# A change to a kernel

A Trainium2 kernel in Tile. Each change is traced through the code before it is run; then its result is given, and at the end why.

## The inputs

From the reference program:

~~~python
kernel_name = 'mk_adj_preln_d2_adj_256_8f8e17'
def setup_inputs(seed: int = 0):
    np.random.seed(seed)
    _w = jnp.asarray
    def _rec_inputs():
        import jax
        import jax.numpy as jnp
        _gk = jax.random.key(seed)
        x = -0.0005207 + 1.001 * jax.random.normal(jax.random.fold_in(_gk, 1), (8, 2048, 256), jnp.float32)
        _w = (1.0 + jnp.arange(2048, dtype=jnp.float32)) ** -0.5
        _w = _w / _w.mean()
        _pij = jnp.clip(0.0078125 * _w[:, None] * _w[None, :], 0.0, 1.0)
        _a = jax.random.uniform(jax.random.fold_in(_gk, 2), (2048, 2048)) < _pij
        adj = _a.astype(jnp.int32)
        return x, adj
    x, adj = _rec_inputs()
    def _L0_gnn_setup():
        import jax, jax.numpy as jnp
        import numpy as np
        import math
        CHUNK = 256
        NUM_HEADS = 4
        EPS = 1e-05
        key = jax.random.key(seed)
        ks = jax.random.split(key, 12)
        B, N, F = (4, 2048, 256)
        x = jax.random.normal(ks[0], (B, N, F), dtype=jnp.float32)
        adj_matrix = jax.random.randint(ks[1], (N, N), 0, 2, dtype=jnp.int32)
        s = 1.0 / math.sqrt(F)
        Wq = jax.random.normal(ks[2], (F, F), dtype=jnp.float32) * s
        bq = jnp.zeros((F,), dtype=jnp.float32)
        Wk = jax.random.normal(ks[3], (F, F), dtype=jnp.float32) * s
        bk = jnp.zeros((F,), dtype=jnp.float32)
        Wv = jax.random.normal(ks[4], (F, F), dtype=jnp.float32) * s
        bv = jnp.zeros((F,), dtype=jnp.float32)
        Wo = jax.random.normal(ks[5], (F, F), dtype=jnp.float32) * s
        bo = jnp.zeros((F,), dtype=jnp.float32)
        gamma = jnp.ones((F,), dtype=jnp.float32)
        beta = jnp.zeros((F,), dtype=jnp.float32)
        return {'x': x, 'adj_matrix': adj_matrix, 'Wq': Wq, 'bq': bq, 'Wk': Wk, 'bk': bk, 'Wv': Wv, 'bv': bv, 'Wo': Wo, 'bo': bo, 'gamma': gamma, 'beta': beta}
    _L0_gnn_all = _L0_gnn_setup()
    _L0_gnn_in = {k: v for k, v in _L0_gnn_all.items() if k in ('Wq', 'bq', 'Wk', 'bk', 'Wv', 'bv', 'Wo', 'bo', 'gamma', 'beta', )}
    del _L0_gnn_all
    def _L1_gnn_setup():
        import jax, jax.numpy as jnp
        import numpy as np
        IN_F = 256
        OUT_F = 256
        ALPHA = 0.01
        NEG_INF = -1000000000.0
        key = jax.random.key(seed)
        k_inp, k_adj, k_W, k_a = jax.random.split(key, 4)
        inp = jax.random.normal(k_inp, (8, 2048, IN_F), dtype=jnp.float32)
        adj = jax.random.randint(k_adj, (2048, 2048), 0, 2, dtype=jnp.int32)
        gain = 1.414
        lim_W = gain * np.sqrt(6.0 / (IN_F + OUT_F))
        W = jax.random.uniform(k_W, (IN_F, OUT_F), minval=-lim_W, maxval=lim_W, dtype=jnp.float32)
        lim_a = gain * np.sqrt(6.0 / (2 * OUT_F + 1))
        a = jax.random.uniform(k_a, (2 * OUT_F, 1), minval=-lim_a, maxval=lim_a, dtype=jnp.float32)
        return {'inp': inp, 'adj': adj, 'W': W, 'a': a}
    _L1_gnn_all = _L1_gnn_setup()
    _L1_gnn_in = {k: v for k, v in _L1_gnn_all.items() if k in ('W', 'a', )}
    del _L1_gnn_all
    return {
        "x": x,
        "adj": adj,
        "L0_gnn_Wq": _L0_gnn_in["Wq"],
        "L0_gnn_bq": _L0_gnn_in["bq"],
        "L0_gnn_Wk": _L0_gnn_in["Wk"],
        "L0_gnn_bk": _L0_gnn_in["bk"],
        "L0_gnn_Wv": _L0_gnn_in["Wv"],
        "L0_gnn_bv": _L0_gnn_in["bv"],
        "L0_gnn_Wo": _L0_gnn_in["Wo"],
        "L0_gnn_bo": _L0_gnn_in["bo"],
        "L0_gnn_gamma": _L0_gnn_in["gamma"],
        "L0_gnn_beta": _L0_gnn_in["beta"],
        "L1_gnn_W": _L1_gnn_in["W"],
        "L1_gnn_a": _L1_gnn_in["a"],
    }
~~~

## The kernel

This version passes the check below.

~~~python
from contextlib import ExitStack
import concourse.bass as bass
import concourse.tile as tile
from concourse import mybir
from concourse.masks import make_identity
from concourse._compat import with_exitstack
F32 = mybir.dt.float32
BF16 = mybir.dt.bfloat16
I32 = mybir.dt.int32
I8 = mybir.dt.int8
AF = mybir.ActivationFunctionType
ALU = mybir.AluOpType
AX = mybir.AxisListType
PSUM = bass.MemoryType.PSUM
P = 128
EPS = 1e-5
HEADS = 4
CHUNK = 256
CLIP = 10.0
SLOPE = 0.01
SHIFT = 30.0
@with_exitstack
def gnn_two_layers(
    ctx: ExitStack,
    tc: tile.TileContext,
    x: bass.AP,
    adj: bass.AP,
    wq: bass.AP,
    bq: bass.AP,
    wk: bass.AP,
    bk: bass.AP,
    wv: bass.AP,
    bv: bass.AP,
    wo: bass.AP,
    bo: bass.AP,
    gamma: bass.AP,
    beta: bass.AP,
    w1: bass.AP,
    a1: bass.AP,
    out: bass.AP,
):
    nc = tc.nc
    B, N, F = x.shape
    FC = F // P
    DH = F // HEADS
    NP = HEADS // 2
    NT = N // P
    NB = 512
    TB = NB // P
    NNB = N // NB
    NCH = N // CHUNK
    KT = CHUNK // P
    SC = float(DH) ** 0.5
    assert F == 256 and DH == 64 and N % NB == 0 and KT == 2
    const = ctx.enter_context(tc.tile_pool(name="const", bufs=1))
    xpool = ctx.enter_context(tc.tile_pool(name="xpool", bufs=2))
    small = ctx.enter_context(tc.tile_pool(name="small", bufs=4))
    ps = ctx.enter_context(tc.tile_pool(name="ps", bufs=2, space=PSUM))
    def ps_s():
        return ps.tile([P, 2, 512], F32, tag="s", name="ps_s")
    def ps_m():
        return ps.tile([P, 512], F32, tag="m", name="ps_m", bufs=4)
    nc.scalar.preload_act_table_set("natural_log_exp_and_others")
    work = ctx.enter_context(tc.tile_pool(name="work", bufs=2, reuse_waits="tile"))
    ident = const.tile([P, P], F32, name="ident")
    make_identity(nc, ident)
    ident_b = const.tile([P, P], BF16, name="ident_b")
    nc.vector.tensor_copy(ident_b, ident)
    neghalf = const.tile([P, TB], F32, name="neghalf")
    nc.gpsimd.memset(neghalf, -0.5)
    negshift = const.tile([P, 1], F32, name="negshift")
    nc.gpsimd.memset(negshift, -SHIFT)
    ones = const.tile([P, DH], F32, name="ones")
    nc.gpsimd.memset(ones, 1.0)
    wqT = const.tile([P, FC, F], F32, name="wqT")
    wkT = const.tile([P, FC, F], F32, name="wkT")
    wvT = const.tile([P, FC, F], F32, name="wvT")
    woT = const.tile([P, FC, F], F32, name="woT")
    w1s = const.tile([P, FC, F + 2], F32, name="w1s")
    bounds = [const.tile([P, NT, NB], I8, name=f"bound{nb}") for nb in range(NNB)]
    lone = const.tile([P, NT], F32, name="lone")
    missing = const.tile([P, NT, 2], F32, name="missing")
    g = const.tile([P, NT, F + 1], F32, name="g")
    nc.gpsimd.memset(g[:, :, F:F + 1], 1.0)
    def row(src):
        return bass.AP(tensor=src.tensor, offset=src.offset, ap=[[0, P], [1, F]])
    def row_bcast(src, name):
        t = const.tile([P, F], F32, name=name)
        nc.sync.dma_start(t, row(src))
        return t
    def column(src, name):
        t = const.tile([P, FC], F32, name=name)
        nc.sync.dma_start(t, src.rearrange("(c p) -> p c", p=P))
        return t
    def load_x(b, nb, tag, bufs):
        t = xpool.tile([P, TB, F], F32, tag=tag, name=tag, bufs=bufs)
        nc.sync.dma_start(t, x[b, nb * NB:(nb + 1) * NB, :].rearrange("(t p) f -> p t f", p=P))
        return t
    def hn_tile(name="hn"):
        return work.tile([P, 2, F], F32, tag="hn", name=name, bufs=5)
    def first(piece):
        piece.first = True
        return piece
    def load_weight(w):
        raw = hn_tile("raw")
        nc.sync.dma_start(raw, w.rearrange("(c p) f -> p c f", p=P))
        return raw
    def turn_weight(raw, wT):
        pt = ps_m()
        for di in range(FC):
            for do in range(FC):
                k = di * FC + do
                nc.tensor.transpose(pt[:, k * P:(k + 1) * P], raw[:, do, di * P:(di + 1) * P], ident)
        nc.vector.tensor_copy(wT.rearrange("p c f -> p (c f)"), pt)
    HALF = N // 2
    def load_rows(t, half):
        rows = xpool.tile([P, HALF], I32, tag="x", name="rows", bufs=NNB)
        nc.sync.dma_start(rows, adj[t * P:(t + 1) * P, half * HALF:(half + 1) * HALF])
        return rows
    def missing_of(rows, t, half):
        z = work.tile([P, HALF], BF16, tag="hn", name="z", bufs=5)
        nc.vector.tensor_scalar(
            z, rows, 0.0, 0.0, op0=ALU.is_equal, op1=ALU.add, accum_out=missing[:, t, half:half + 1]
        )
        return z
    def turn_missing(z):
        pt = ps.tile([P, 8, P], BF16, tag="m", name="ps_z", bufs=4)
        for k in range(8):
            nc.tensor.transpose(pt[:, k, :], z[:, k * P:(k + 1) * P], ident_b)
        return pt
    def keep_bounds(pt, t, half):
        nc.scalar.activation(
            bounds[t // TB][:, half * 8:(half + 1) * 8, (t % TB) * P:(t % TB + 1) * P], pt, AF.Copy,
            scale=-2.0 * CLIP * SC, bias=CLIP * SC,
        )
    def find_lone():
        nc.vector.tensor_reduce(lone, missing, AX.X, ALU.add)
        nc.vector.tensor_scalar(lone, lone, float(N), None, op0=ALU.is_equal)
    def adjacency(t0):
        got = {}
        parts = [(t0 + i, half) for i in range(TB) for half in range(2)]
        def load(i):
            got[i] = load_rows(*parts[i])
        def find(i):
            got[i] = missing_of(got[i], *parts[i])
        def turn(i):
            got[i] = turn_missing(got[i])
        def keep(i):
            keep_bounds(got.pop(i), *parts[i])
        todo = {}
        for i in range(len(parts)):
            for at, piece in ((2 * i - 4, load), (2 * i, find), (2 * i, turn)):
                todo.setdefault(at, []).append(lambda piece=piece, i=i: piece(i))
            todo.setdefault(2 * i + 1, []).append(first(lambda i=i: keep(i)))
        return todo
    def norm_stats(t4, mv, tiles):
        for t in tiles:
            stats = small.tile([P, 6], F32, tag="stats", name="stats")
            nc.vector.bn_stats(stats, t4[:, t, :])
            nc.vector.bn_aggr(mv[:, t, :], stats)
    def norm_power(mv, rn):
        ve = small.tile([P, TB], F32, tag="ve", name="ve", bufs=2)
        nc.vector.tensor_scalar_add(ve, mv[:, :, 1], EPS)
        nc.gpsimd.tensor_tensor(rn[:, 0, :], ve, neghalf, op=ALU.pow)
    def norm_shift(mv, rn):
        nc.vector.scalar_tensor_tensor(
            rn[:, 1, :], mv[:, :, 0], -1.0, rn[:, 0, :], op0=ALU.mult, op1=ALU.mult
        )
    def norm_tiles(tag, bufs):
        mv = small.tile([P, TB, 2], F32, tag="mv", name="mv")
        rn = small.tile([P, 2, TB], F32, tag=tag, name=tag, bufs=bufs)
        return mv, rn
    def normed(t4, rn, t2):
        hn = hn_tile()
        for i in range(2):
            t = 2 * t2 + i
            nc.scalar.activation(
                hn[:, i, :], t4[:, t, :], AF.Relu, bias=rn[:, 1, t:t + 1], scale=rn[:, 0, t:t + 1]
            )
        return hn
    def transposed(hns, c):
        pt = ps_m()
        for t in range(TB):
            nc.tensor.transpose(pt[:, t * P:(t + 1) * P], hns[t // 2][:, t % 2, c * P:(c + 1) * P], ident)
        return pt
    class Projection:
        def __init__(self, b):
            self.b = b
            self.q = self.k = self.v = None
            self.x, self.mv, self.rn, self.hns, self.hT = {}, {}, {}, {}, {}
        def load(self, nb):
            self.x[nb] = load_x(self.b, nb, "xp", 2)
        def stats(self, nb, tiles):
            if tiles[0] == 0:
                self.mv[nb], self.rn[nb] = norm_tiles("krn", 2 * NNB)
            norm_stats(self.x[nb], self.mv[nb], tiles)
            if tiles[-1] == TB - 1:
                norm_power(self.mv[nb], self.rn[nb])
        def shift(self, nb):
            norm_shift(self.mv[nb], self.rn[nb])
        def norm(self, nb, t2):
            self.hns.setdefault(nb, []).append(normed(self.x[nb], self.rn[nb], t2))
        def turn(self, nb, c):
            if c == 0:
                self.hT[nb] = work.tile([P, FC, NB], F32, tag="hT", name="hT")
            pt = transposed(self.hns[nb], c)
            if c == 0:
                nc.vector.tensor_copy(self.hT[nb][:, 0, :], pt)
            else:
                nc.scalar.activation(self.hT[nb][:, 1, :], pt, AF.Copy)
        def tiles(self):
            self.q = [work.tile([P, N], F32, tag=f"q{i}", name=f"q{i}", bufs=1) for i in range(NP)]
            self.k = [work.tile([P, N], F32, tag=f"k{i}", name=f"k{i}", bufs=1) for i in range(NP)]
        def qk(self, nb):
            cols = slice(nb * NB, (nb + 1) * NB)
            for w, b_c, dst in ((wqT, bq_c, self.q), (wkT, bk_c, self.k)):
                for do in range(FC):
                    pp = ps_m()
                    for di in range(FC):
                        nc.tensor.matmul(
                            pp, w[:, di, do * P:(do + 1) * P], self.hT[nb][:, di, :],
                            start=di == 0, stop=di == FC - 1,
                        )
                    nc.scalar.activation(dst[do][:, cols], pp, AF.Identity, bias=b_c[:, do:do + 1])
        def values(self, nb):
            if self.v is None:
                self.v = work.tile([P, NT, F], F32, tag="v", name="v", bufs=1)
            for t2 in range(TB // 2):
                pp = ps_m()
                for i in range(2):
                    t = 2 * t2 + i
                    for di in range(FC):
                        nc.tensor.matmul(
                            pp[:, i * F:(i + 1) * F], self.hT[nb][:, di, t * P:(t + 1) * P], wvT[:, di, :],
                            start=di == 0, stop=di == FC - 1,
                        )
                t0 = nb * TB + 2 * t2
                nc.vector.tensor_tensor(
                    self.v[:, t0:t0 + 2, :], pp.rearrange("p (i f) -> p i f", i=2),
                    bv_r[:, None, :].to_broadcast([P, 2, F]), op=ALU.add,
                )
    class Attention:
        STEPS = [(nb, p, j) for nb in range(NNB) for p in range(NP) for j in range(NCH)]
        def __init__(self, proj):
            self.q, self.k, self.v = proj.q, proj.k, proj.v
            self.es, self.both, self.num, self.rz, self.ctxT = {}, {}, {}, {}, {}
        def front(self, n):
            nb, p, j = self.STEPS[n]
            ss = []
            for kt in range(KT):
                mt = j * KT + kt
                s = ps_s()
                for i in range(2):
                    nc.tensor.matmul(
                        s[:, i, :], self.k[p][i * DH:(i + 1) * DH, mt * P:(mt + 1) * P],
                        self.q[p][i * DH:(i + 1) * DH, nb * NB:(nb + 1) * NB], start=True, stop=True,
                    )
                ss.append(s)
            es = self.es[n] = []
            for kt in range(KT):
                mt = j * KT + kt
                e = work.tile([P, 2, NB], F32, tag="e", name="e", bufs=6)
                nc.vector.scalar_tensor_tensor(
                    e, ss[kt], -CLIP * SC, bounds[nb][:, mt, :][:, None, :].to_broadcast([P, 2, NB]),
                    op0=ALU.max, op1=ALU.min,
                )
                nc.scalar.activation(e, e, AF.Exp, scale=1.0 / SC)
                es.append(e)
            both = self.both[n] = work.tile([P, 2, NB], F32, tag="both", name="both")
            nc.gpsimd.tensor_tensor(both, es[0], es[1], op=ALU.add)
        def back(self, n):
            nb, p, j = self.STEPS[n]
            es, both = self.es.pop(n), self.both.pop(n)
            num = self.num[n] = ps_m()
            for kt in range(KT):
                for i in range(2):
                    h = 2 * p + i
                    nc.tensor.matmul(
                        num[i * DH:(i + 1) * DH, :], self.v[:, j * KT + kt, h * DH:(h + 1) * DH],
                        es[kt][:, i, :], start=kt == 0, stop=kt == KT - 1,
                    )
            total = ps_m()
            for i in range(2):
                nc.tensor.matmul(total[i * DH:(i + 1) * DH, :], ones, both[:, i, :], start=True, stop=True)
            rz = self.rz[n] = work.tile([P, NB], F32, tag="rz", name="rz", bufs=3)
            nc.scalar.activation(rz, total, AF.Ln)
            nc.scalar.activation(rz, rz, AF.Exp, scale=-1.0)
        def close(self, n):
            nb, p, j = self.STEPS[n]
            num, rz = self.num.pop(n), self.rz.pop(n)
            if (p, j) == (0, 0):
                self.ctxT[nb] = work.tile([P, NP, NB], F32, tag="ctx", name="ctxT")
            dst = self.ctxT[nb][:, p, :]
            if j == 0:
                nc.vector.tensor_tensor(dst, num, rz, op=ALU.mult)
            else:
                nc.vector.tensor_tensor(rz, num, rz, op=ALU.mult)
                nc.gpsimd.tensor_tensor(dst, dst, rz, op=ALU.add)
    class Between:
        def __init__(self, nb, proj, attention, sd, sums):
            self.nb, self.proj, self.attention, self.sd, self.sums = nb, proj, attention, sd, sums
            self.hn0, self.pp, self.hns = {}, {}, []
        def load(self):
            self.x4 = load_x(self.proj.b, self.nb, "x", NNB)
        def residual(self, t2):
            self.hn0[t2] = normed(self.x4, self.proj.rn[self.nb], t2)
        def output(self, t2):
            ctxT = self.attention.ctxT[self.nb]
            pp = self.pp[t2] = ps_m()
            for i in range(2):
                t = 2 * t2 + i
                for c in range(FC):
                    nc.tensor.matmul(
                        pp[:, i * F:(i + 1) * F], ctxT[:, c, t * P:(t + 1) * P], woT[:, c, :],
                        start=c == 0, stop=c == FC - 1,
                    )
        def take(self, t2):
            if t2 == 0:
                self.o4 = work.tile([P, TB, F], F32, tag="o4", name="o4", bufs=1)
                self.mv, self.rn = norm_tiles("rn", 4)
            nc.vector.tensor_tensor(
                self.o4[:, 2 * t2:2 * t2 + 2, :], self.pp[t2].rearrange("p (i f) -> p i f", i=2),
                self.hn0[t2], op=ALU.add,
            )
        def bias(self):
            nc.vector.tensor_tensor(
                self.o4, self.o4, bo_r[:, None, :].to_broadcast([P, TB, F]), op=ALU.add
            )
        def stats(self, tiles):
            norm_stats(self.o4, self.mv, tiles)
            if tiles[-1] == TB - 1:
                norm_power(self.mv, self.rn)
        def shift(self):
            norm_shift(self.mv, self.rn)
        def scaled(self):
            for t in range(TB):
                o = self.o4[:, t, :]
                nc.scalar.activation(
                    o, o, AF.Identity, bias=self.rn[:, 1, t:t + 1], scale=self.rn[:, 0, t:t + 1]
                )
        def gamma(self):
            nc.vector.tensor_tensor(
                self.o4, self.o4, gamma_r[:, None, :].to_broadcast([P, TB, F]), op=ALU.mult
            )
        def beta(self):
            nc.vector.tensor_tensor(
                self.o4, self.o4, beta_r[:, None, :].to_broadcast([P, TB, F]), op=ALU.add
            )
        def add(self):
            nc.gpsimd.tensor_tensor(self.x4, self.x4, self.o4, op=ALU.add)
        def stats1(self, tiles):
            if tiles[0] == 0:
                self.mv1, self.rn1 = norm_tiles("rn", 4)
            norm_stats(self.x4, self.mv1, tiles)
            if tiles[-1] == TB - 1:
                norm_power(self.mv1, self.rn1)
        def shift1(self):
            norm_shift(self.mv1, self.rn1)
        def norm1(self, t2):
            self.hns.append(normed(self.x4, self.rn1, t2))
        def turn1(self, c):
            self.pt = transposed(self.hns, c)
        def keep1(self, c):
            if c == 0:
                self.hT = work.tile([P, FC, NB], F32, tag="hT", name="hT")
            nc.scalar.activation(
                self.hT[:, c, :], self.pt, AF.Copy, accum_out=self.sums[:, self.nb, c:c + 1]
            )
        def values(self, t):
            pp = self.pp[t] = ps_m()
            for di in range(FC):
                nc.tensor.matmul(
                    pp[:, 0:F + 2], self.hT[:, di, t * P:(t + 1) * P], w1s[:, di, :],
                    start=di == 0, stop=di == FC - 1,
                )
        def keep(self, t):
            pp = self.pp[t]
            at = self.nb * TB + t
            nc.scalar.activation(g[:, at, 0:F], pp[:, 0:F], AF.Copy)
            nc.vector.tensor_copy(self.sd[:, :, at], pp[:, F:F + 2])
        def beside(self):
            return {
                0: [self.load],
                2: [lambda: self.residual(0), lambda: self.output(0)],
                3: [lambda: self.take(0), lambda: self.residual(1), lambda: self.output(1)],
                4: [lambda: self.take(1)],
                5: [self.bias],
                6: [lambda: self.stats(range(0, 2))],
                7: [lambda: self.stats(range(2, 4))],
                8: [self.shift, self.scaled],
                9: [self.gamma],
                10: [self.beta, self.add],
                11: [lambda: self.stats1(range(0, 2))],
                12: [lambda: self.stats1(range(2, 4))],
                13: [self.shift1, lambda: self.norm1(0), lambda: self.norm1(1)],
                14: [lambda: self.turn1(0)],
                15: [lambda: self.keep1(0), lambda: self.turn1(1)],
                16: [lambda: self.keep1(1), lambda: self.values(0)],
                17: [lambda: self.keep(0), lambda: self.values(1)],
                18: [lambda: self.keep(1), lambda: self.values(2)],
                19: [lambda: self.keep(2), lambda: self.values(3)],
                20: [lambda: self.keep(3)],
            }
    class Layer1:
        def __init__(self, b, xs, sd, sums):
            self.b, self.xs, self.sd, self.sums = b, xs, sd, sums
            self.src = {}
        def mean(self):
            hsum = small.tile([P, FC], F32, tag="hsum", name="hsum", bufs=1)
            nc.vector.tensor_reduce(hsum, self.sums.rearrange("p n c -> p c n"), AX.X, ALU.add)
            pm = ps_m()[:, 0:F]
            for c in range(FC):
                nc.tensor.matmul(
                    pm, hsum[:, c:c + 1].to_broadcast([P, P]), w1s[:, c, 0:F], start=c == 0, stop=c == FC - 1
                )
            self.average = work.tile([P, F], F32, tag="mean", name="mean", bufs=1)
            nc.scalar.activation(self.average, pm, AF.Relu, scale=1.0 / N)
        def targets(self):
            self.cd = small.tile([P, 2, NT], F32, tag="cd", name="cd", bufs=2)
            nc.scalar.activation(self.cd[:, 0, :], self.sd[:, 1, :], AF.Exp)
            nc.scalar.activation(self.cd[:, 1, :], self.sd[:, 1, :], AF.Exp, scale=SLOPE, bias=negshift)
        def sources(self, nb):
            pt = ps_m() if nb < 2 or nb % 2 else ps_s()[:, 0, :]
            for i in range(TB):
                t = TB * nb + i
                nc.tensor.transpose(
                    pt[:, i * P:(i + 1) * P], self.sd[:, 0, t:t + 1].to_broadcast([P, P]), ident
                )
            self.src[nb] = work.tile([P, NB], F32, tag="hn", name="src", bufs=5)
            nc.scalar.activation(self.src[nb], pt, AF.Exp, scale=1.0 - SLOPE, bias=negshift)
        def weights(self, nb, j2):
            w = work.tile([P, 2, NB], F32, tag="e", name="w", bufs=6)
            for i in range(2):
                j = 2 * j2 + i
                nc.vector.tensor_scalar(
                    w[:, i, :], self.src[nb], self.cd[:, 0, j:j + 1], self.cd[:, 1, j:j + 1],
                    op0=ALU.mult, op1=ALU.max,
                )
            nc.vector.scalar_tensor_tensor(
                w, bounds[nb][:, 2 * j2:2 * j2 + 2, :], 0.0, w, op0=ALU.is_gt, op1=ALU.mult
            )
            return w
        def accumulators(self, nb):
            if nb % 2 == 0:
                return [a[:, i, :] for a in (ps_s(), ps_s()) for i in range(2)]
            return [ps_m() for _ in range(TB)]
        def products(self, accs, w, j2):
            for i in range(2):
                j = 2 * j2 + i
                for t in range(TB):
                    nc.tensor.matmul(
                        accs[t][:, 0:F + 1], w[:, i, t * P:(t + 1) * P], g[:, j, :],
                        start=j == 0, stop=j == NT - 1,
                    )
        def finish(self, nb, accs):
            x4 = self.xs[nb]
            for t in range(TB):
                acc = accs[t]
                rz = small.tile([P, 1], F32, tag="rz1", name="rz1")
                nc.vector.tensor_scalar(rz, acc[:, F:F + 1], 1e-37, None, op0=ALU.max)
                nc.vector.reciprocal(rz, rz)
                r = work.tile([P, F], F32, tag="r", name="r")
                nc.scalar.activation(r, acc[:, 0:F], AF.Relu, scale=rz)
                nc.vector.scalar_tensor_tensor(
                    r, self.average, lone[:, nb * TB + t:nb * TB + t + 1], r, op0=ALU.mult, op1=ALU.add
                )
                nc.gpsimd.tensor_tensor(x4[:, t, :], x4[:, t, :], r, op=ALU.add)
            nc.sync.dma_start(out[self.b, nb * NB:(nb + 1) * NB, :].rearrange("(t p) f -> p t f", p=P), x4)
    E = mybir.EngineType
    ctx.enter_context(tc.manual_schedule(engines={E.PE, E.DVE, E.Activation, E.Pool}))
    STEPS = len(Attention.STEPS)
    PER = STEPS // NNB
    proj = Projection(0)
    raws = {}
    proj.load(0)
    for name, w in (("q", wq), ("k", wk), ("v", wv)):
        raws[name] = load_weight(w)
    bq_c = column(bq, "bq_c")
    bk_c = column(bk, "bk_c")
    bv_r = row_bcast(bv, "bv_r")
    proj.load(1)
    nearest = [(t, half) for t in range(TB) for half in range(2)]
    rows = {i: load_rows(*nearest[i]) for i in range(4)}
    proj.stats(0, range(TB))
    for name, wT in (("q", wqT), ("k", wkT), ("v", wvT)):
        turn_weight(raws[name], wT)
    proj.shift(0)
    proj.norm(0, 0)
    proj.norm(0, 1)
    proj.turn(0, 0)
    proj.turn(0, 1)
    proj.tiles()
    bo_r = row_bcast(bo, "bo_r")
    gamma_r = row_bcast(gamma, "gamma_r")
    beta_r = row_bcast(beta, "beta_r")
    for nb in range(NNB):
        if nb + 1 < NNB:
            proj.stats(nb + 1, range(TB))
            proj.shift(nb + 1)
            proj.norm(nb + 1, 0)
            proj.norm(nb + 1, 1)
        for i in (2 * nb, 2 * nb + 1):
            pt = turn_missing(missing_of(rows.pop(i), *nearest[i]))
            keep_bounds(pt, *nearest[i])
            if i + 4 < len(nearest):
                rows[i + 4] = load_rows(*nearest[i + 4])
        proj.qk(nb)
        if nb + 1 < NNB:
            proj.turn(nb + 1, 0)
            proj.turn(nb + 1, 1)
        if nb + 2 < NNB:
            proj.load(nb + 2)
        proj.values(nb)
    def layer1_weight():
        nc.sync.dma_start(w1s[:, :, 0:F], w1.rearrange("(c p) f -> p c f", p=P))
    def layer1_vector(i):
        a_r = work.tile([P, F], F32, tag="r", name="a_r")
        nc.sync.dma_start(a_r, row(a1[i * F:(i + 1) * F, 0]))
        prod = hn_tile("prod")
        for c in range(FC):
            nc.vector.scalar_tensor_tensor(
                prod[:, c, :], w1s[:, c, 0:F], 1.0, a_r, op0=ALU.mult, op1=ALU.mult,
                accum_out=w1s[:, c, F + i:F + i + 1],
            )
    once = {
        1: [lambda: raws.update(o=load_weight(wo)), layer1_weight],
        4: [lambda: turn_weight(raws["o"], woT)],
        5: [lambda: layer1_vector(0)],
        6: [lambda: layer1_vector(1)],
        NNB * PER - PER: [find_lone],
    }
    for nb in range(1, NNB):
        for at, pieces in adjacency(nb * TB).items():
            once.setdefault(max((nb - 1) * PER + at, 0), []).extend(pieces)
    for piece in once.pop(0):
        piece()
    att = Attention(proj)
    att.front(0)
    for b in range(B):
        sd = small.tile([P, 2, NT], F32, tag="sd", name="sd", bufs=2)
        sums = small.tile([P, NNB, FC], F32, tag="sums", name="sums", bufs=2)
        blocks = [Between(nb, proj, att, sd, sums) for nb in range(NNB)]
        last = blocks[NNB - 1]
        ahead = Projection(b + 1) if b + 1 < B else None
        todo = {}
        def at(n, *pieces):
            todo.setdefault(n, []).extend(pieces)
        for nb in range(NNB - 1):
            for n, pieces in blocks[nb].beside().items():
                at((nb + 1) * PER + n, *pieces)
        if b == 0:
            for n, pieces in once.items():
                at(n, *pieces)
        at(STEPS - 6, last.load)
        at(STEPS, lambda: last.residual(0), lambda: last.residual(1))
        if ahead:
            for nb in range(NNB):
                start = 2 + PER * nb - (nb > 0)
                if nb == 0:
                    ahead.load(0)
                else:
                    at(start - 8, lambda nb=nb: ahead.load(nb))
                at(start, lambda nb=nb: ahead.stats(nb, range(0, 2)))
                at(start + 1, lambda nb=nb: ahead.stats(nb, range(2, 4)))
                at(start + 2, lambda nb=nb: ahead.shift(nb))
            at(STEPS - 11, lambda: ahead.load(0))
            at(STEPS - 10, lambda: ahead.load(1))
            at(STEPS - 5, lambda: ahead.norm(0, 0))
            at(STEPS - 4, lambda: ahead.norm(0, 1))
            at(STEPS - 3, lambda: ahead.turn(0, 0))
            at(STEPS - 2, lambda: ahead.turn(0, 1))
        for n in range(1, STEPS + 1):
            pieces = todo.pop(n, [])
            for piece in pieces:
                if hasattr(piece, "first"):
                    piece()
            if n < STEPS:
                att.front(n)
            att.back(n - 1)
            if n >= 2:
                att.close(n - 2)
            for piece in pieces:
                if not hasattr(piece, "first"):
                    piece()
        late = [piece for n in sorted(todo) for piece in todo[n]]
        def some(k):
            for _ in range(min(k, len(late))):
                late.pop(0)()
        att.close(STEPS - 1)
        if ahead:
            ahead.norm(1, 0)
            ahead.norm(1, 1)
            ahead.tiles()
            some(2)
            ahead.qk(0)
        some(2)
        last.output(0)
        last.output(1)
        last.take(0)
        last.take(1)
        last.bias()
        last.stats(range(TB))
        some(2)
        if ahead:
            ahead.load(2)
            ahead.turn(1, 0)
            ahead.turn(1, 1)
            ahead.values(0)
        last.shift()
        last.scaled()
        last.gamma()
        last.beta()
        last.add()
        some(len(late))
        if ahead:
            ahead.norm(2, 0)
            ahead.norm(2, 1)
            ahead.load(3)
            ahead.qk(1)
        last.stats1(range(TB))
        last.shift1()
        if ahead:
            ahead.turn(2, 0)
            ahead.turn(2, 1)
            ahead.values(1)
        last.norm1(0)
        last.norm1(1)
        if ahead:
            ahead.norm(3, 0)
            ahead.norm(3, 1)
            ahead.qk(2)
        last.turn1(0)
        last.keep1(0)
        last.turn1(1)
        last.keep1(1)
        if ahead:
            ahead.values(2)
            ahead.turn(3, 0)
            ahead.turn(3, 1)
        for t in range(TB):
            last.values(t)
            last.keep(t)
        one = Layer1(b, [blk.x4 for blk in blocks], sd, sums)
        if ahead:
            ahead.qk(3)
        one.targets()
        one.sources(0)
        one.sources(1)
        if ahead:
            ahead.values(3)
        one.mean()
        pieces = [(nb, j2) for nb in range(NNB) for j2 in range(NT // 2)]
        ws, accs, done = {}, {}, None
        for i in range(2):
            ws[i] = one.weights(*pieces[i])
        for i, (nb, j2) in enumerate(pieces):
            if i + 2 < len(pieces):
                ws[i + 2] = one.weights(*pieces[i + 2])
            if j2 == 0:
                accs[nb] = one.accumulators(nb)
            if j2 == 2 and nb + 1 < NNB and nb + 1 not in one.src:
                one.sources(nb + 1)
            one.products(accs[nb], ws.pop(i), j2)
            if j2 == 1 and nb > 0:
                one.finish(nb - 1, accs.pop(nb - 1))
            if ahead and i == len(pieces) - 3:
                proj = ahead
                att = Attention(proj)
                att.front(0)
        one.finish(NNB - 1, accs.pop(NNB - 1))
_INS = [
    "x", "adj", "L0_gnn_Wq", "L0_gnn_bq", "L0_gnn_Wk", "L0_gnn_bk", "L0_gnn_Wv", "L0_gnn_bv",
    "L0_gnn_Wo", "L0_gnn_bo", "L0_gnn_gamma", "L0_gnn_beta", "L1_gnn_W", "L1_gnn_a",
]
def kernel(**inputs):
    import numpy as _np
    import concourse.bacc as _bacc
    import concourse.tile as _tile
    from concourse import mybir as _mybir
    from concourse.bass_utils import run_bass_kernel_spmd as _run
    nc = _bacc.Bacc("TRN2", target_bir_lowering=False, num_devices=1)
    arrays, args = {}, []
    for name in _INS:
        a = _np.ascontiguousarray(inputs[name])
        arrays[f"in_{name}_dram"] = a
        args.append(nc.dram_tensor(f"in_{name}_dram", a.shape, _mybir.dt.from_np(a.dtype), kind="ExternalInput").ap())
    shape = tuple(arrays["in_x_dram"].shape)
    args.append(nc.dram_tensor("out_0_dram", shape, F32, kind="ExternalOutput").ap())
    with _tile.TileContext(nc) as tc:
        gnn_two_layers(tc, *args)
    r = _run(nc, [arrays], core_ids=[0])
    return r.results[0]["out_0_dram"]
~~~

## The check

Each version is built for the chip and then run in the instruction-level simulator with its race detector on. The run must end, and the outputs must be finite and agree with the reference within bounds. A version can fail by a data race, a semaphore race, a deadlock, NaN or inf, wrong values, a read of memory that it has not written, or a refusal by the build. The simulator fills memory that was never written with NaN and refuses most reads of bytes that still belong to an earlier tile. Tile gives a tile its slot at its first write; tiles of one tag take their slots in the order in which the code first writes them, while other ready work may be reordered; a deadlock over slots is found when the kernel is built. The race detector takes semaphore waits and drains, with what follows from them, as order. Queue order serves between TensorE's matmuls and transposes, except in the row-tile case below; on another engine it does not order a compute instruction's write after an earlier compute instruction's read, whatever the distance. It also counts as data races, when nothing orders them, two engines on one PSUM bank and 32-partition quadrant, reads included; two matmuls from different row tiles of one tiling mode into one bank and quadrant; and two Pool instructions in which different Q7 cores both read or both write the same 16 partitions, the cores being counted from each operand's start partition. A wait on an engine's compute instruction covers its earlier compute instructions. Most reads of SBUF or PSUM bytes last written under another tensor's name are refused, padding included.

## Change 1, to the kernel above

~~~diff
--- before.py
+++ after.py
@@ -58,8 +58,17 @@
     ps = ctx.enter_context(tc.tile_pool(name="ps", bufs=2, space=PSUM))
     def ps_s():
         return ps.tile([P, 2, 512], F32, tag="s", name="ps_s")
+    def ps_n():
+        return ps.tile([P, 512], F32, tag="n", name="ps_n")
+    def ps_t():
+        return ps.tile([P, 512], F32, tag="t", name="ps_t")
+    turn_about = [False, 0]
     def ps_m():
-        return ps.tile([P, 512], F32, tag="m", name="ps_m", bufs=4)
+        if turn_about[0]:
+            turn_about[1] += 1
+            if turn_about[1] % 2:
+                return ps_n()
+        return ps_t()
     nc.scalar.preload_act_table_set("natural_log_exp_and_others")
     work = ctx.enter_context(tc.tile_pool(name="work", bufs=2, reuse_waits="tile"))
     ident = const.tile([P, P], F32, name="ident")
@@ -124,7 +133,7 @@
         )
         return z
     def turn_missing(z):
-        pt = ps.tile([P, 8, P], BF16, tag="m", name="ps_z", bufs=4)
+        pt = ps.tile([P, 8, P], BF16, tag="t", name="ps_z")
         for k in range(8):
             nc.tensor.transpose(pt[:, k, :], z[:, k * P:(k + 1) * P], ident_b)
         return pt
@@ -243,59 +252,118 @@
         STEPS = [(nb, p, j) for nb in range(NNB) for p in range(NP) for j in range(NCH)]
         def __init__(self, proj):
             self.q, self.k, self.v = proj.q, proj.k, proj.v
-            self.es, self.both, self.num, self.rz, self.ctxT = {}, {}, {}, {}, {}
-        def front(self, n):
+            self.s, self.e, self.both, self.num, self.total, self.rz, self.ctxT = ({} for _ in range(7))
+        def logits(self, n, i, kt):
             nb, p, j = self.STEPS[n]
-            ss = []
-            for kt in range(KT):
-                mt = j * KT + kt
-                s = ps_s()
+            rows = slice(i * DH, (i + 1) * DH)
+            for c in range(2):
+                at = (j * KT + kt) * P + c * DH
+                nc.tensor.matmul(
+                    self.s[n][i][c * DH:(c + 1) * DH, kt, :], self.k[p][rows, at:at + DH],
+                    self.q[p][rows, nb * NB:(nb + 1) * NB], start=True, stop=True,
+                )
+        def values(self, n, half, kt, start=False, stop=False):
+            nb, p, j = self.STEPS[n]
+            rows = slice(half * DH, (half + 1) * DH)
+            for i in range(2):
+                h = 2 * p + i
+                nc.tensor.matmul(
+                    self.num[n][i * DH:(i + 1) * DH, :], self.v[rows, j * KT + kt, h * DH:(h + 1) * DH],
+                    self.e[n][rows, i * KT + kt, :], start=start, stop=stop,
+                )
+        def sums(self, n, half, start=False, stop=False):
+            rows = slice(half * DH, (half + 1) * DH)
+            for i in range(2):
+                nc.tensor.matmul(
+                    self.total[n][i * DH:(i + 1) * DH, :], ones[rows, :], self.both[n][rows, i, :],
+                    start=start, stop=stop,
+                )
+        def products(self, n, m):
+            if n is not None:
+                self.s[n] = [ps_s() for _ in range(2)]
+            if m is not None:
+                self.num[m] = ps_n()
+            if n is not None and m is not None:
+                self.logits(n, 0, 0)
+                self.values(m, 1, 0, start=True)
+                self.logits(n, 0, 1)
+                self.values(m, 1, 1)
+                self.total[m] = ps_t()
+                self.sums(m, 0, start=True)
+                self.logits(n, 1, 0)
+                self.values(m, 0, 0)
+                self.logits(n, 1, 1)
+                self.values(m, 0, 1, stop=True)
+                self.sums(m, 1, stop=True)
+            elif n is not None:
+                for kt in range(KT):
+                    for i in range(2):
+                        self.logits(n, i, kt)
+            elif m is not None:
+                nb, p, j = self.STEPS[m]
+                for kt in range(KT):
+                    for i in range(2):
+                        h = 2 * p + i
+                        nc.tensor.matmul(
+                            self.num[m][i * DH:(i + 1) * DH, :],
+                            self.v[:, j * KT + kt, h * DH:(h + 1) * DH], self.e[m][:, i * KT + kt, :],
+                            start=kt == 0, stop=kt == KT - 1,
+                        )
+                self.total[m] = ps_t()
                 for i in range(2):
                     nc.tensor.matmul(
-                        s[:, i, :], self.k[p][i * DH:(i + 1) * DH, mt * P:(mt + 1) * P],
-                        self.q[p][i * DH:(i + 1) * DH, nb * NB:(nb + 1) * NB], start=True, stop=True,
+                        self.total[m][i * DH:(i + 1) * DH, :], ones, self.both[m][:, i, :],
+                        start=True, stop=True,
                     )
-                ss.append(s)
-            es = self.es[n] = []
-            for kt in range(KT):
-                mt = j * KT + kt
-                e = work.tile([P, 2, NB], F32, tag="e", name="e", bufs=6)
-                nc.vector.scalar_tensor_tensor(
-                    e, ss[kt], -CLIP * SC, bounds[nb][:, mt, :][:, None, :].to_broadcast([P, 2, NB]),
-                    op0=ALU.max, op1=ALU.min,
-                )
-                nc.scalar.activation(e, e, AF.Exp, scale=1.0 / SC)
-                es.append(e)
-            both = self.both[n] = work.tile([P, 2, NB], F32, tag="both", name="both")
-            nc.gpsimd.tensor_tensor(both, es[0], es[1], op=ALU.add)
-        def back(self, n):
+        def exponentials(self, n, i):
             nb, p, j = self.STEPS[n]
-            es, both = self.es.pop(n), self.both.pop(n)
-            num = self.num[n] = ps_m()
-            for kt in range(KT):
-                for i in range(2):
-                    h = 2 * p + i
-                    nc.tensor.matmul(
-                        num[i * DH:(i + 1) * DH, :], self.v[:, j * KT + kt, h * DH:(h + 1) * DH],
-                        es[kt][:, i, :], start=kt == 0, stop=kt == KT - 1,
-                    )
-            total = ps_m()
-            for i in range(2):
-                nc.tensor.matmul(total[i * DH:(i + 1) * DH, :], ones, both[:, i, :], start=True, stop=True)
+            if i == 0:
+                self.e[n] = work.tile([P, 2 * KT, NB], F32, tag="e", name="e", bufs=3)
+            e = self.e[n][:, i * KT:(i + 1) * KT, :]
+            nc.vector.scalar_tensor_tensor(
+                e, self.s[n][i], -CLIP * SC, bounds[nb][:, j * KT:(j + 1) * KT, :], op0=ALU.max, op1=ALU.min
+            )
+            nc.scalar.activation(e, e, AF.Exp, scale=1.0 / SC)
+        def add(self, n):
+            self.both[n] = work.tile([P, 2, NB], F32, tag="both", name="both")
+            e = self.e[n].rearrange("p (i k) q -> p k i q", k=KT)
+            nc.gpsimd.tensor_tensor(self.both[n], e[:, 0], e[:, 1], op=ALU.add)
+        def invert(self, n):
             rz = self.rz[n] = work.tile([P, NB], F32, tag="rz", name="rz", bufs=3)
-            nc.scalar.activation(rz, total, AF.Ln)
+            nc.scalar.activation(rz, self.total.pop(n), AF.Ln)
             nc.scalar.activation(rz, rz, AF.Exp, scale=-1.0)
-        def close(self, n):
+            del self.e[n], self.both[n]
+        def scale(self, n):
             nb, p, j = self.STEPS[n]
-            num, rz = self.num.pop(n), self.rz.pop(n)
+            num, rz = self.num.pop(n), self.rz[n]
             if (p, j) == (0, 0):
                 self.ctxT[nb] = work.tile([P, NP, NB], F32, tag="ctx", name="ctxT")
-            dst = self.ctxT[nb][:, p, :]
-            if j == 0:
-                nc.vector.tensor_tensor(dst, num, rz, op=ALU.mult)
-            else:
-                nc.vector.tensor_tensor(rz, num, rz, op=ALU.mult)
+            dst = self.ctxT[nb][:, p, :] if j == 0 else rz
+            nc.vector.tensor_tensor(dst, num, rz, op=ALU.mult)
+        def gather(self, n):
+            nb, p, j = self.STEPS[n]
+            rz = self.rz.pop(n)
+            if j > 0:
+                dst = self.ctxT[nb][:, p, :]
                 nc.gpsimd.tensor_tensor(dst, dst, rz, op=ALU.add)
+        def period(self, n):
+            steps = len(self.STEPS)
+            front = n if n < steps else None
+            back = n - 2 if 0 <= n - 2 < steps else None
+            close = n - 3 if 0 <= n - 3 < steps else None
+            self.products(front, back)
+            if close is not None:
+                self.scale(close)
+            if front is not None:
+                self.exponentials(front, 0)
+            if 0 <= n - 1 < steps:
+                self.add(n - 1)
+            if back is not None:
+                self.invert(back)
+            if front is not None:
+                self.exponentials(front, 1)
+            if close is not None:
+                self.gather(close)
     class Between:
         def __init__(self, nb, proj, attention, sd, sums):
             self.nb, self.proj, self.attention, self.sd, self.sums = nb, proj, attention, sd, sums
@@ -344,7 +412,7 @@
             )
         def beta(self):
             nc.vector.tensor_tensor(
-                self.o4, self.o4, beta_r[:, None, :].to_broadcast([P, TB, F]), op=ALU.add
+                self.x4, self.x4, beta_r[:, None, :].to_broadcast([P, TB, F]), op=ALU.add
             )
         def add(self):
             nc.gpsimd.tensor_tensor(self.x4, self.x4, self.o4, op=ALU.add)
@@ -381,25 +449,24 @@
         def beside(self):
             return {
                 0: [self.load],
-                2: [lambda: self.residual(0), lambda: self.output(0)],
-                3: [lambda: self.take(0), lambda: self.residual(1), lambda: self.output(1)],
-                4: [lambda: self.take(1)],
-                5: [self.bias],
-                6: [lambda: self.stats(range(0, 2))],
-                7: [lambda: self.stats(range(2, 4))],
-                8: [self.shift, self.scaled],
-                9: [self.gamma],
-                10: [self.beta, self.add],
+                3: [lambda: self.residual(0), lambda: self.output(0)],
+                4: [first(lambda: self.take(0)), lambda: self.residual(1), lambda: self.output(1)],
+                5: [first(lambda: self.take(1))],
+                6: [self.bias],
+                7: [lambda: self.stats(range(0, 2))],
+                8: [lambda: self.stats(range(2, 4))],
+                9: [self.shift, self.scaled, self.beta],
+                10: [self.gamma, self.add],
                 11: [lambda: self.stats1(range(0, 2))],
                 12: [lambda: self.stats1(range(2, 4))],
                 13: [self.shift1, lambda: self.norm1(0), lambda: self.norm1(1)],
                 14: [lambda: self.turn1(0)],
-                15: [lambda: self.keep1(0), lambda: self.turn1(1)],
-                16: [lambda: self.keep1(1), lambda: self.values(0)],
-                17: [lambda: self.keep(0), lambda: self.values(1)],
-                18: [lambda: self.keep(1), lambda: self.values(2)],
-                19: [lambda: self.keep(2), lambda: self.values(3)],
-                20: [lambda: self.keep(3)],
+                15: [first(lambda: self.keep1(0)), lambda: self.turn1(1)],
+                16: [first(lambda: self.keep1(1)), lambda: self.values(0)],
+                17: [first(lambda: self.keep(0)), lambda: self.values(1)],
+                18: [first(lambda: self.keep(1)), lambda: self.values(2)],
+                19: [first(lambda: self.keep(2)), lambda: self.values(3)],
+                20: [first(lambda: self.keep(3))],
             }
     class Layer1:
         def __init__(self, b, xs, sd, sums):
@@ -428,25 +495,27 @@
                 )
             self.src[nb] = work.tile([P, NB], F32, tag="hn", name="src", bufs=5)
             nc.scalar.activation(self.src[nb], pt, AF.Exp, scale=1.0 - SLOPE, bias=negshift)
-        def weights(self, nb, j2):
-            w = work.tile([P, 2, NB], F32, tag="e", name="w", bufs=6)
-            for i in range(2):
-                j = 2 * j2 + i
+        def weights(self, nb, j4):
+            w = work.tile([P, 4, NB], F32, tag="e", name="w", bufs=3)
+            for i in range(4):
+                j = 4 * j4 + i
                 nc.vector.tensor_scalar(
                     w[:, i, :], self.src[nb], self.cd[:, 0, j:j + 1], self.cd[:, 1, j:j + 1],
                     op0=ALU.mult, op1=ALU.max,
                 )
-            nc.vector.scalar_tensor_tensor(
-                w, bounds[nb][:, 2 * j2:2 * j2 + 2, :], 0.0, w, op0=ALU.is_gt, op1=ALU.mult
-            )
+                if i % 2:
+                    two = w[:, i - 1:i + 1, :]
+                    nc.vector.scalar_tensor_tensor(
+                        two, bounds[nb][:, j - 1:j + 1, :], 0.0, two, op0=ALU.is_gt, op1=ALU.mult
+                    )
             return w
         def accumulators(self, nb):
             if nb % 2 == 0:
                 return [a[:, i, :] for a in (ps_s(), ps_s()) for i in range(2)]
-            return [ps_m() for _ in range(TB)]
-        def products(self, accs, w, j2):
-            for i in range(2):
-                j = 2 * j2 + i
+            return [ps_n(), ps_t(), ps_n(), ps_t()]
+        def products(self, accs, w, j4):
+            for i in range(4):
+                j = 4 * j4 + i
                 for t in range(TB):
                     nc.tensor.matmul(
                         accs[t][:, 0:F + 1], w[:, i, t * P:(t + 1) * P], g[:, j, :],
@@ -471,6 +540,7 @@
     STEPS = len(Attention.STEPS)
     PER = STEPS // NNB
     proj = Projection(0)
+    turn_about[0] = True
     raws = {}
     proj.load(0)
     for name, w in (("q", wq), ("k", wk), ("v", wv)):
@@ -535,7 +605,8 @@
     for piece in once.pop(0):
         piece()
     att = Attention(proj)
-    att.front(0)
+    att.period(0)
+    att.period(1)
     for b in range(B):
         sd = small.tile([P, 2, NT], F32, tag="sd", name="sd", bufs=2)
         sums = small.tile([P, NNB, FC], F32, tag="sums", name="sums", bufs=2)
@@ -569,16 +640,18 @@
             at(STEPS - 4, lambda: ahead.norm(0, 1))
             at(STEPS - 3, lambda: ahead.turn(0, 0))
             at(STEPS - 2, lambda: ahead.turn(0, 1))
-        for n in range(1, STEPS + 1):
+            at(STEPS, ahead.tiles, lambda: ahead.norm(1, 0), lambda: ahead.norm(1, 1), lambda: ahead.qk(0))
+        turn_about[0] = False
+        for n in sorted(todo):
+            if n < 2:
+                for piece in todo.pop(n):
+                    piece()
+        for n in range(2, STEPS + 2):
             pieces = todo.pop(n, [])
             for piece in pieces:
                 if hasattr(piece, "first"):
                     piece()
-            if n < STEPS:
-                att.front(n)
-            att.back(n - 1)
-            if n >= 2:
-                att.close(n - 2)
+            att.period(n)
             for piece in pieces:
                 if not hasattr(piece, "first"):
                     piece()
@@ -586,13 +659,8 @@
         def some(k):
             for _ in range(min(k, len(late))):
                 late.pop(0)()
-        att.close(STEPS - 1)
-        if ahead:
-            ahead.norm(1, 0)
-            ahead.norm(1, 1)
-            ahead.tiles()
-            some(2)
-            ahead.qk(0)
+        turn_about[0] = True
+        att.period(STEPS + 2)
         some(2)
         last.output(0)
         last.output(1)
@@ -649,24 +717,24 @@
         if ahead:
             ahead.values(3)
         one.mean()
-        pieces = [(nb, j2) for nb in range(NNB) for j2 in range(NT // 2)]
-        ws, accs, done = {}, {}, None
-        for i in range(2):
-            ws[i] = one.weights(*pieces[i])
-        for i, (nb, j2) in enumerate(pieces):
-            if i + 2 < len(pieces):
-                ws[i + 2] = one.weights(*pieces[i + 2])
-            if j2 == 0:
+        pieces = [(nb, j4) for nb in range(NNB) for j4 in range(NT // 4)]
+        ws, accs = {0: one.weights(0, 0)}, {}
+        for i, (nb, j4) in enumerate(pieces):
+            if i + 1 < len(pieces):
+                ws[i + 1] = one.weights(*pieces[i + 1])
+            if j4 == 0:
                 accs[nb] = one.accumulators(nb)
-            if j2 == 2 and nb + 1 < NNB and nb + 1 not in one.src:
+            if j4 == 1 and nb + 1 < NNB and nb + 1 not in one.src:
                 one.sources(nb + 1)
-            one.products(accs[nb], ws.pop(i), j2)
-            if j2 == 1 and nb > 0:
+            one.products(accs[nb], ws.pop(i), j4)
+            if j4 == 0 and nb > 0:
                 one.finish(nb - 1, accs.pop(nb - 1))
             if ahead and i == len(pieces) - 3:
                 proj = ahead
                 att = Attention(proj)
-                att.front(0)
+                att.period(0)
+            if ahead and i == len(pieces) - 2:
+                att.period(1)
         one.finish(NNB - 1, accs.pop(NNB - 1))
 _INS = [
     "x", "adj", "L0_gnn_Wq", "L0_gnn_bq", "L0_gnn_Wk", "L0_gnn_bk", "L0_gnn_Wv", "L0_gnn_bv",
~~~

### Trace

1. The hunks in order.
- PSUM tag "m" (4 slots) becomes tags "n" and "t" (2 slots each, one bank per slot); `ps_m` alternates while `turn_about[0]` is set, otherwise gives "t".
- `ps_z` moves to tag "t".
- `Attention` rewritten: `logits`, `values`, `sums` use 64-row operands; `e` becomes [P, 4, NB] with 3 slots; `num` on "n", `total` on "t"; `period` staggers the stages.
- `beta` adds into `x4` instead of `o4`.
- `beside` shifts steps and marks the PSUM readers `first`.
- `weights` [P, 4, NB], 3 slots; odd accumulators n, t, n, t; `products` four j per piece.
- `turn_about` set before the prologue.
- `period(0)`, `period(1)` replace `front(0)`.
- Main loop runs n = 2 to 65; `ahead.tiles`, `norm(1, ·)`, `qk(0)` move to n = 64.
- `period(66)` after the loop.
- Layer 1 loop: 16 pieces, one `weights` ahead, `period(0)` at i = 13, `period(1)` at i = 14.

2. Space. PSUM: "s" 2 × 2 banks, "n" 2, "t" 2, total 8 banks as before. `ps_z` is 8 × 128 × 2 = 2048 bytes, equal to a "t" slot. Tag "e" goes from 6 × 4 KiB to 3 × 8 KiB, 24 KiB either way.

3. Shapes and values of the new matmuls. `logits`: lhsT `k[p][rows, at:at+64]` is [64, 64], rhs [64, 512], output partitions c·64 to c·64+63 of bank kt, so partition order matches key `(j*KT+kt)*128 + partition`. `s[n][i]` is [P, kt, 512], matching `bounds[nb][:, 2j:2j+2, :]`. `e` index `i*KT+kt` agrees in `exponentials`, `values` and the rearrange in `add`. Both halves together contract all 128 keys. `start=True` in `values(m, 1, 0)` for i = 0 clears bits on quadrants 0-1 and for i = 1 on quadrants 2-3; the groups are in different quadrants, so neither clears the other. Arithmetic holds.

4. Row tiles. TensorE order in `products` for n = 2, m = 0, each call two matmuls, all 64 × 64 tiles:
- `logits(2,0,0)`: rows 0-63, s0 bank 0
- `values(0,1,0)`: rows 64-127, num
- `logits(2,0,1)`: rows 0-63, s0 bank 1
- `values(0,1,1)`: rows 64-127, num
- `sums(0,0)`: rows 0-63, total
- `logits(2,1,0)`: rows 64-127, s1 bank 0
- `values(0,0,0)`: rows 0-63, num
- `logits(2,1,1)`: rows 64-127, s1 bank 1
- `values(0,0,1)`: rows 0-63, num
- `sums(0,1)`: rows 64-127, total

`num[0][0:64]` is written from row tile 64 and then from row tile 0; `total[0][0:64]` from row tile 0 and then from row tile 64. Same bank, same quadrants, same tiling mode. The Trainium skill, "PSUM — Partial Sum Buffer", states that different row tiles may not access one bank at once, that software must synchronise them, and that such writes raise a collision or give wrong sums.

5. Does anything order `values(0,1,1)` before `values(0,0,0)`? The check accepts queue order between TensorE instructions except across row tiles of one tiling mode in one bank and quadrant, so for this pair a wait or an explicit drain covering the earlier matmul is needed. Tile gives two TensorE instructions queue order only. An indirect path would need another engine's instruction that waited on TensorE after `values(0,1,1)` and that `values(0,0,0)` or an earlier matmul waits on. The waits in between: `sums(0,0)` waits on Pool's `add(0)` from period 1 and on the earlier tenant of its "t" slot; `logits(2,1,0)` waits on VectorE's `exponentials(1, 1)` to free its "s" slot. All of these stand earlier in the code and follow only earlier matmuls. `values(0,0,0)` reads `v` and `e[0]`, long written. No wait covers the pair. For `total`: between `sums(0,0)` and `sums(0,1)` lie only `logits` and `values`, whose producers also precede period 2. The interleaving only puts distance between the writes; the Trainium skill, "TensorE: Matmul & The Clock Gate", gives matmuls program order at start and end while row tiles run overlapped, and the check does not count distance. Both pairs are races, at n = 2 of batch 0, and again at n = 30 and n = 63.

6. Earlier faults: periods 0 and 1. Only `logits` runs; head 0 (rows 0-63) writes tile s0, head 1 writes s1, so each bank sees one row tile. Slot reuse in period 1 waits on VectorE's reads of period 0, which cover the matmuls. The prologue alternates n and t, each tile read straight after its write. Clean.

7. Slot cycles, since a build deadlock would come first. Tag "e": e[2] takes the third slot; e[3] needs e[0], last read by `values(0,…)` in period 2. Tag "n": `num[m]` written in period m+2, read by `scale` in period m+3; `num[m+2]` comes in period m+4. Tag "t" in the loop: `total[m]` freed by `invert` in its own period; at most two side tiles from the period before are read by `first` pieces. For block 0 and the adjacency in batch 0: `keep1(0)` tile written after period 30, read before 31; at n = 32 `turn` and `values(0)` of block 0 both write a "t" tile after `total` is freed, filling both slots; before period 33 `keep(0)` and the adjacency `keep` are both `first` and free them. Tags "rz" (3) and "both" (2) live two periods at most.

8. The tail. `values(0)` of block 2 is written after period 64 and read `first` at 65; `qk(0)` in between cycles through the other "t" slot, each tile read by ScalarE at once. `values(1)` after period 65 holds a "t" slot until `late`. Period 66 has only `scale(63)`, `gather(63)`. `some(2)` runs `keep(1)`, `values(2)`; that tile is read by `keep(2)` at the second `some(2)`, with two `output` tiles between, one per tag, so its tag holds two. `values(3)` and `keep(3)` have three `ahead` tiles... `turn(1,0)`, `turn(1,1)` and two in `values(0)`, four in all, each read at once through the free slot. `ahead.tiles` at n = 64 rewrites q and k after the last `logits` at n = 63.

9. Layer 1. Block 1 accumulators hold all four n and t slots; `sources(2)` uses `ps_s()`, freed by `finish(0)` at j4 = 0. `sources(3)` at nb = 2 uses `ps_m` after `finish(1)`. At i = 13: w13, w14 and e[0] fill "e", and w12 is done. At i = 14: w15 takes w13's slot, e[1] takes w14's after `products`. "s" is free after `finish(2)` at i = 12. No cycle.

10. `beta` into `x4` at step 9 follows `residual(0)`, `residual(1)` at steps 3 and 4; in the tail both run at n = 64. The sum x4 + beta + gamma·o4 is unchanged.

11. Weighing. Space, slots and values close. The writes into `num` and `total` from two row tiles have no wait between them, on every schedule, first in period 2 of batch 0. The forecast is a data race on a PSUM bank.

Verdict before the run: it fails with a data race (chance of passing: 7 in 100).

### Result

The version failed with a data race.

~~~text
PsumBankConflict: PSUM bank conflict (core 0): PE WRITE(ps_n_579) and the earlier PE WRITE(ps_n_579) both use PSUM bank 0, partitions 0-31, and nothing orders them: the earlier instruction is PE instruction #275 and engine PE is only synchronized with PE instructions through #268. PSUM collision: two Tensor Engine matmuls from different row tiles (stationary operands at SBUF partitions 64 and 0, tiling mode 64x64) write the same PSUM bank quadrant (partitions 0-63 and 0-63) without ordering. The PE array runs different row tiles of one tiling mode concurrently; on trn2 this is NRT error 1004 (PSUM_COLLISION) at 4 or more fp32 columns per matmul and silently wrong sums at 1-2 columns.
Prior Instruction I-586 :  PE Matmult out=[dt.float32@ps_n_579_set:[[512, 64], [1, 512]]] in=[dt.float32@e_547_set+131584:[[2048, 64], [1, 512]], dt.float32@v_271_set+262400:[[4096, 64], [1, 64]]] start_tensor_calc=False stop_tensor_calc=False tile_size=(64, 64) tile_position=(64, 0) 
Current Instruction I-593 :  PE Matmult out=[dt.float32@ps_n_579_set:[[512, 64], [1, 512]]] in=[dt.float32@e_547_set:[[2048, 64], [1, 512]], dt.float32@v_271_set:[[4096, 64], [1, 64]]] start_tensor_calc=False stop_tensor_calc=False tile_size=(64, 64) tile_position=(0, 0) 
~~~

## Trying a fix

Steps 4 and 5 found this. I-586, e offset 131584 and tile position (64, 0), is `values(0, 1, 1)`; I-593, position (0, 0), is `values(0, 0, 0)`; both write `ps_n_579`. A repair must give `num` and `total` one row tile; contracting all 128 keys needs no extra bank.

~~~diff
--- before.py
+++ after.py
@@ -263,20 +263,16 @@
                     self.q[p][rows, nb * NB:(nb + 1) * NB], start=True, stop=True,
                 )
-        def values(self, n, half, kt, start=False, stop=False):
+        def values(self, n, i, kt):
             nb, p, j = self.STEPS[n]
-            rows = slice(half * DH, (half + 1) * DH)
-            for i in range(2):
-                h = 2 * p + i
-                nc.tensor.matmul(
-                    self.num[n][i * DH:(i + 1) * DH, :], self.v[rows, j * KT + kt, h * DH:(h + 1) * DH],
-                    self.e[n][rows, i * KT + kt, :], start=start, stop=stop,
-                )
-        def sums(self, n, half, start=False, stop=False):
-            rows = slice(half * DH, (half + 1) * DH)
-            for i in range(2):
-                nc.tensor.matmul(
-                    self.total[n][i * DH:(i + 1) * DH, :], ones[rows, :], self.both[n][rows, i, :],
-                    start=start, stop=stop,
-                )
+            h = 2 * p + i
+            nc.tensor.matmul(
+                self.num[n][i * DH:(i + 1) * DH, :], self.v[:, j * KT + kt, h * DH:(h + 1) * DH],
+                self.e[n][:, i * KT + kt, :], start=kt == 0, stop=kt == KT - 1,
+            )
+        def sums(self, n, i):
+            nc.tensor.matmul(
+                self.total[n][i * DH:(i + 1) * DH, :], ones, self.both[n][:, i, :],
+                start=True, stop=True,
+            )
         def products(self, n, m):
             if n is not None:
@@ -286,14 +282,14 @@
             if n is not None and m is not None:
                 self.logits(n, 0, 0)
-                self.values(m, 1, 0, start=True)
+                self.values(m, 1, 0)
                 self.logits(n, 0, 1)
                 self.values(m, 1, 1)
                 self.total[m] = ps_t()
-                self.sums(m, 0, start=True)
+                self.sums(m, 0)
                 self.logits(n, 1, 0)
                 self.values(m, 0, 0)
                 self.logits(n, 1, 1)
-                self.values(m, 0, 1, stop=True)
-                self.sums(m, 1, stop=True)
+                self.values(m, 0, 1)
+                self.sums(m, 1)
             elif n is not None:
                 for kt in range(KT):
~~~

Each head's `num` half now takes two 128-row matmuls, `kt` 0 and 1, and each `total` half takes one, so every write to those banks comes from one row tile. The two heads start in different quadrants and clear no bits of each other. Each `s` tile still sees one head's rows. Slots and the order of first writes stay as built. A fault later in the run, in the tail or layer 1, could still show, but the traced counts close there. Chance of passing: 87 in 100.

The patched version passed the check.

The run confirms that full-row contraction removes the race and that slots, values, tail and layer 1 hold; the patched version was not run on a chip. The patch cures the fault and gives up the 64-row split of `values` and `sums`, so only `logits` still has 64-row operands, which `front` had before the change too. "A repair must give `num` and `total` one row tile" is too strong: a semaphore wait at each row-tile change would also serve.

## Why change 1 failed

The rule comes from the message and from the Trainium skill, "PSUM — Partial Sum Buffer": matmuls from different row tiles of one tiling mode into one bank and quadrant need a wait, and queue order does not serve. Before the change, `back` used all 128 rows, one row tile.

The hazard is real on trn2, error 1004 at these 512 columns. Whether the five matmuls in between keep the pair apart on a chip, neither the message nor the runs show.

The trace in hindsight. Steps 4 and 5 decided it: they listed the row tile of each matmul and found only waits from earlier periods.

Step 6 has one false sentence: only `ps_m` alternates n and t in the prologue, while `ps_z` always takes "t", and the `ps_z` tile written by `once.pop(0)` is read only after period 1, by its `keep`. Nothing else takes a "t" slot in between, so the verdict of clean holds. Step 8 mends its own count of `ahead` tiles, from three to four.

Step 5's races on `total` and at n = 30 and n = 63 were not shown by a run, since the message stops at the first pair; the patched version removes both pairs in every period that has a front and a back. It leaves the tiles and the order of their first writes as they were, so its pass supports steps 2 and 7 to 10 on space, values and slots, and step 3 on `logits` and the layout of `e`.

To carry over. When matmuls of one tiling mode that contract fewer than 128 rows write one PSUM bank, as the 64-row halves of a split contraction do, list the start partition of each matmul's operands. Wherever the row tile changes within a bank and quadrant, look for an order that rests on a semaphore wait or a drain, directly or through another engine. Interleaving other matmuls between the writes is not such an order.
